# A change to a kernel

A Trainium2 kernel in raw Bass. Each change is traced through the code before it is run; then its result is given, and at the end why.

## The inputs

The reference program's inputs, by name, type and shape:

~~~text
L0_attn_X: float32 [1, 1024, 256]
L0_attn_Wq: float32 [256, 256]
L0_attn_Wk: float32 [256, 64]
L0_attn_Wv: float32 [256, 64]
L0_attn_Wo: float32 [256, 256]
L0_ffn_gate_weight: float32 [16, 256]
L0_ffn_expert_bias: float32 [16]
L0_ffn_gate_proj: float32 [16, 128, 256]
L0_ffn_up_proj: float32 [16, 128, 256]
L0_ffn_down_proj: float32 [16, 256, 128]
L0_ffn_shared_gate: float32 [128, 256]
L0_ffn_shared_up: float32 [128, 256]
L0_ffn_shared_down: float32 [256, 128]
L0_c: float32 [1, 256]
L0_wmod: float32 [256, 1536]
L1_attn_Wq: bfloat16 [4, 256, 256]
L1_attn_bq: bfloat16 [4, 256]
L1_attn_Wk: bfloat16 [4, 256, 256]
L1_attn_bk: bfloat16 [4, 256]
L1_attn_Wv: bfloat16 [4, 256, 256]
L1_attn_bv: bfloat16 [4, 256]
L1_attn_Wo: bfloat16 [4, 256, 256]
L1_attn_bo: bfloat16 [4, 256]
L1_ffn_gate_w: float32 [64, 256]
L1_ffn_gate_bias: float32 [64]
L1_ffn_w1: float32 [64, 64, 256]
L1_ffn_w2: float32 [64, 256, 64]
L1_ffn_shared_up: float32 [256, 256]
L1_ffn_shared_down: float32 [256, 256]
L1_c: float32 [1, 256]
L1_wmod: float32 [256, 1536]
~~~

## The kernel

This version passes the check below. Parts that the changes do not touch are left out, as marked.

~~~python
import concourse.bass as bass
from concourse import mybir
from concourse.alu_op_type import AluOpType as ALU
from contextlib import ExitStack
import itertools
import numpy as np
F32 = mybir.dt.float32
F32R = mybir.dt.float32r
BF16 = mybir.dt.bfloat16
I32 = mybir.dt.int32
ACT = mybir.ActivationFunctionType
AX = mybir.AxisListType
P = 128
T = 1024
D = 256
NJ = T // P
NC = D // P
HALF = 512
NH = T // HALF
BANKS = 8
EPS = 1e-5
HEADS, KV_HEADS, DH = 32, 8, 8
GQ = HEADS // KV_HEADS
QUAD = 32
M_HI, M_LO = 3 * DH, 3 * DH + 1
# ... lines 26 to 31 left out
class Order:
    def __init__(self, eng, sem):
        self.eng, self.sem, self.done, self.peak = eng, sem, 0, 0
    def mark(self, ins):
        ins.then_inc(self.sem, 1)
        self.done = self.done + 1
        return ins
    def settle(self):
        self.eng.wait_ge(self.sem, self.done)
# ... lines 41 to 43 left out
class Chip:
    def __init__(self, nc, ctx):
        self.nc, self.ctx = nc, ctx
        self.ps = ctx.enter_context(nc.psum_tensor("ps", [P, BANKS, HALF], F32))
        self.xT = self.sb("xT", [P, NC, T])
        self.h_hi = self.sb("h_hi", [P, NC, T], F32R)
        self.h_lo = self.sb("h_lo", [P, NC, T], F32R)
        self.ident = self.sb("ident", [P, P])
        self.mods = [self.sb(f"mod{i}", [P, 12]) for i in range(2)]
        self.part_sems = [self.sem("ln_" + s) for s in
# ... lines 54 to 58 left out
    def sem(self, name):
        return self.ctx.enter_context(self.nc.semaphore(name))
# ... lines 61 to 68 left out
class Modulation:
    loaded = False
    def __init__(self, nc, chip, ctx, layer, c_cols, wmod):
        n = f"mo{layer}_"
        self.nc, self.chip, self.mod, self.c_cols, self.wmod = nc, chip, chip.mods[layer], c_cols, wmod
# ... lines 74 to 77 left out
        self.raw = chip.sb(n + "raw", [P, 6 * NC], ctx=ctx)
        self.w_in, self.c_done, self.act_done, self.mm_done, self.kept, self.ready, self.order_sem = (
            chip.sem(n + s) for s in ("w_in", "c_in", "act", "mm", "kept", "ready", "ord"))
# ... lines 81 to 96 left out
    def keep(self, act, bank):
        act.wait_ge(self.mm_done, 1)
        self.nc.scalar.activation(self.raw[:], self.chip.ps[:, bank, 0:6 * NC], ACT.Copy).then_inc(self.kept, 1)
    def columns(self, dve, source, done):
        nc, tmp = self.nc, self.tmp
        order = Order(dve, self.order_sem)
# ... lines 103 to 115 left out
def first_load(nc, chip, x, ident, others, att):
    with ExitStack() as ctx:
        xt = chip.sb("x_tok", [P, NJ, D], ctx=ctx)
        x_in = [chip.sem(f"fl_x{i}") for i in range(NH)]
        id_in, turned = (chip.sem("fl_" + s) for s in ("id", "turned"))
# ... lines 121 to 152 left out
    def __init__(self, chip, ctx, name, xn=None, hf=None, pair=None):
# ... lines 154 to 170 left out
class NormPart:
    STATS, INVERT = 9, 2 + 3 * RSQRT_STEPS
    def __init__(self, nc, chip, tiles, layer, shift, scale, half, token_banks, back_banks, inverts=1):
        self.nc, self.chip, self.layer, self.shift, self.scale, self.half = nc, chip, layer, shift, scale, half
# ... lines 175 to 183 left out
        (self.tok_ready, self.rstd_ready, self.xn_act, self.xn_dve, self.back_ready,
         self.hi_ready, self.hf_ready, self.lo_ready, self.order_sem) = chip.part_sems
    def order(self, dve):
        order = Order(dve, self.order_sem)
# ... lines 188 to 234 left out
    def scale_dve(self, dve):
        for j in (2, 3):
            self.nc.vector.tensor_scalar(self.xn[:, j, :], self.tokens(j), self.mv[:, j, 0:1], self.rstd[:, j:j + 1],
                                         ALU.subtract, ALU.mult).then_inc(self.xn_dve, 1)
# ... lines 239 to 247 left out
    def finish_act(self, act):
        chip, nc = self.chip, self.nc
# ... lines 250 to 256 left out
        for c in range(NC):
            if c:
                act.wait_ge(self.hf_ready, self.k + 1)
            nc.scalar.activation(chip.h_hi[:, c, self.columns()], self.hf[:, c, :], ACT.Copy).then_inc(self.hi_ready, 1)
    def finish_scale(self, dve):
        chip, nc = self.chip, self.nc
# ... lines 263 to 268 left out
    def finish_low(self, dve):
        chip, nc = self.chip, self.nc
        for c in range(NC):
# ... lines 272 to 274 left out
            nc.vector.tensor_tensor(chip.h_lo[:, c, self.columns()], self.hf[:, c, :],
                                    chip.h_hi[:, c, self.columns()].bitcast(F32), ALU.subtract)\
                .then_inc(self.lo_ready, 1)
    def done(self, eng):
        eng.wait_ge(self.lo_ready, NC * self.k + NC)
# ... lines 280 to 314 left out
def three_parts(pe_out, nc, w_hi, w_lo, m_hi, m_lo, chunks, opens=True, closes=True):
    n = 3 * len(chunks)
    i = 0
    for k in chunks:
        for w, m in ((w_hi, m_hi), (w_hi, m_lo), (w_lo, m_hi)):
            last = nc.tensor.matmul(pe_out, w(k), m(k), start=(opens and i == 0), stop=(closes and i == n - 1))
            i += 1
    return last
class Attention0Weights:
    loaded = True
    def __init__(self, nc, chip, ctx, wq, wk, wv, output, rep_q, rep_k, lanes):
        self.nc = nc
        self.sources = (wq, 0, D), (wk, D, D + 64), (wv, D + 64, D + 128)
        self.constants = rep_q, rep_k, lanes
        self.raw = chip.sb("ap_w", [P, NC, D + 2 * 64], ctx=ctx)
        self.wd = [chip.sb(f"ap_wd{i}", [P, NC, 5, 2, 64], F32R, ctx) for i in range(2)]
        self.wv = [chip.sb(f"ap_wv{i}", [P, NC, 64], F32R, ctx) for i in range(2)]
        self.rk = output.out[:, 0:4, :].rearrange("p j (g n) -> p (j g) n", n=P)
        self.rk_r = chip.sb("ap_rk_r", [P, KV_HEADS, P], F32R, ctx)
        self.rq = chip.sb("ap_rq", [P, 2, P], ctx=ctx)
        self.lane = chip.sb("ap_lane", [P, 2], ctx=ctx)
        self.w_in, self.c_in, self.w_split, self.r_ready, self.v_zeroed, self.order_sem = (
            chip.sem("ap_" + s) for s in ("w", "c", "split", "r", "vz", "sord"))
    def load(self, sp):
        rep_q, rep_k, lanes = self.constants
        for w, a, b in self.sources:
            sp.dma_start(self.raw[:, :, a:b], w.rearrange("(k p) n -> p k n", p=P)).then_inc(self.w_in, 16)
# ... lines 342 to 344 left out
    def split(self, pool, repq_r, id_r, ident):
        nc, order = self.nc, Order(pool, self.order_sem)
        pool.wait_ge(self.w_in, 48)
        wide = [self.raw[:, k, 0:5 * 64].rearrange("p (t n) -> p t n", t=5).unsqueeze(2).to_broadcast([P, 5, 2, 64])
                for k in range(NC)]
        v = self.raw[:, :, 5 * 64:6 * 64]
        for k in range(NC):
            order.mark(nc.gpsimd.tensor_copy(self.wd[0][:, k], wide[k]))
        order.link(nc.gpsimd.tensor_copy(self.wv[0][:], v))
        for k in range(NC):
            order.mark(nc.gpsimd.tensor_tensor(self.wd[1][:, k], wide[k], self.wd[0][:, k].bitcast(F32),
                                               ALU.subtract))
        order.settle()
        nc.gpsimd.tensor_tensor(self.wv[1][:], v, self.wv[0][:].bitcast(F32), ALU.subtract)\
# ... lines 359 to 365 left out
class Attention0:
    loaded = True
    KREPS = 4
    def __init__(self, nc, chip, ctx, wq, wk, wv, output, rep_q, rep_k, lanes):
        self.nc, self.chip, self.output = nc, chip, output
        self.qT = chip.sb("a_qT", [P, 5, T], F32R, ctx)
        self.krep = chip.sb("a_krep", [P, self.KREPS, T], F32R, ctx)
        self.vall = chip.sb("a_vall", [P, KV_HEADS, NJ, QUAD], ctx=ctx)
        self.repq_r = chip.sb("a_repq_r", [P, 2, P], F32R, ctx)
        self.id_r = chip.sb("a_id_r", [P, P], F32R, ctx)
        self.kk = [chip.sb(f"a_kk{i}", [P, GQ, T], F32R, ctx) for i in range(2)]
        self.zeroed, self.kk_done = (chip.sem("a_" + s) for s in ("zeroed", "kk_done"))
        self.weights = Attention0Weights(nc, chip, ctx, wq, wk, wv, output, rep_q, rep_k, lanes)
    def clear_some(self, dve):
        self.nc.vector.memset(self.kk[0][:].bitcast(mybir.dt.uint32), 0).then_inc(self.zeroed, 1)
    def clear_rest(self, pool):
        self.nc.gpsimd.memset(self.vall[:], 0.0).then_inc(self.weights.v_zeroed, 1)
        self.nc.gpsimd.memset(self.kk[1][:].bitcast(mybir.dt.uint32), 0).then_inc(self.zeroed, 1)
        pool.wait_ge(self.weights.v_zeroed, 1)
        self.nc.gpsimd.memset(self.vall[:, :, :, DH:DH + 1], 1.0).then_inc(self.zeroed, 1)
    def load(self, sp):
        self.weights.load(sp)
        self.output.load(sp)
    def split(self, pool):
        self.weights.split(pool, self.repq_r, self.id_r, self.chip.ident)
        self.output.split(pool, self.nc.gpsimd)
# ... lines 392 to 398 stand in the diff
    SCALE = float(DH) ** -0.5
    BLOCKS, BLOCKS_Q = GQ * NJ, GQ * NH
    SCORE_BANKS, MAX_BANKS, MAX_SIZE, PVB = (0, 2), (4, 6), (2, 1), 7
    QA_STEP, QB_STEP, TURN_STEP = 3, 6, 4
    TURN_LAST, OUT_TURN, OUT_PRODUCTS = 3, 4, 6
    ao = att.output
    with ExitStack() as ctx:
        qT, krep, vall, repq_r, id_r, out, kk = att.qT, att.krep, att.vall, att.repq_r, att.id_r, att.output.out, att.kk
        weights = att.weights
        wd, wvp, rk_r, lane = weights.wd, weights.wv, weights.rk_r, weights.lane
        hi = chip.sb("ap_hi", [P, 2, HALF], F32R, ctx)
        qa = chip.sb("ac_qa", [P, 2, HALF], F32R, ctx)
        qb = chip.sb("ac_qb", [P, 2, HALF], F32R, ctx)
        probs = chip.sb("ac_p", [P, SLOTS, GQ, HALF], ctx=ctx)
        ot = chip.sb("ac_ot", [P, 2, HALF], ctx=ctx)
        part = chip.sb("ac_mxp", [P, 2, BLOCKS], ctx=ctx)
# ... lines 415 to 423 stand in the diff
            return u // NH, u % NH
        def head_of(pair, tile):
            return pair + 2 * tile
# ... lines 427 to 434 stand in the diff
        def s_take(key):
# ... lines 436 to 451 stand in the diff
                s_take(("rep", AT_KEYS[i]))
            if i in AT_JOB:
                s_take(("job", AT_JOB[i]))
        s_take(("qb", 0))
        for u in range(UNITS):
            for kt in range(STEPS):
                if kt == REP_STEP and u % NH == 0 and KREPS <= u // NH + 3 < KV_HEADS:
                    s_take(("rep", u // NH + 3))
                if kt == QA_STEP and u + 2 < UNITS:
                    s_take(("qa", u + 2))
                if kt == QB_STEP and u + 1 < UNITS:
                    s_take(("qb", u + 1))
                for pair in range(2):
                    s_take((u, kt, pair))
        m_place = {}
        def m_until(blocks):
            taken = []
            done = m_until.blocks
            while done < min(blocks, UNITS * BLOCKS):
                n = len(m_place)
                size = min(MAX_SIZE[n % 2], BLOCKS - done % BLOCKS)
                m_place[done] = n, size
                taken.append(done)
                done += size
# ... lines 476 to 488 stand in the diff
        def maxima_of(u):
# ... lines 490 to 495 stand in the diff
                n, slot, before, job = s_place[key]
                if before:
                    pe.wait_ge(score_free, before)
                if job:
                    pe.wait_ge(job_done, job)
                return SCORE_BANKS[slot]
            def m_bank(key):
                n, _ = m_place[key]
# ... lines 504 to 524 stand in the diff
                for j in range(NJ):
                    last = nc.tensor.transpose(ps[:, bank, j * width:(j + 1) * width],
                                               vT[:, j // 4, (j % 4) * P:(j % 4 + 1) * P],
                                               chip.ident[0:width, 0:width])
                last.then_inc(score_full, 1)
            def keys(g):
                bank = s_bank(("rep", g))
                if g == 0:
                    pe.wait_ge(weights.r_ready, 1)
                    pe.wait_ge(job_done, NH)
                for half in range(NH):
                    last = nc.tensor.matmul(ps[:, bank + half, :], rk_r[:, g, :],
                                            qT[:, 4, half * HALF:(half + 1) * HALF], start=True, stop=True)
# ... lines 538 to 544 stand in the diff
            def spread_q_max(u):
                g, qh = group_of(u)
                bank = s_bank(("qb", u))
                pe.wait_ge(m_ready, u + 1)
                nc.tensor.matmul(ps[:, bank, :], repq_r[:, g % 2, :], qT[:, g // 2, qh * HALF:(qh + 1) * HALF],
                                 start=True, stop=False)
                for q in range(4):
                    last = nc.tensor.matmul(ps[:, bank, q * P:(q + 1) * P], m4[:, u % 2, q, :], id_r[:],
                                            start=False, stop=(q == 3))
                last.then_inc(score_full, 1)
            def max_blocks(x):
                bank = m_bank(x)
                for i in range(m_place[x][1]):
                    u, p = divmod(x + i, BLOCKS)
                    g, qh = group_of(u)
                    j, pair, half, tile = p // BLOCKS_Q, p // (2 * NH) % 2, p // 2 % NH, p % 2
                    h, rows = head_of(pair, tile), tile_rows(tile)
                    if p == 0:
                        pe.wait_ge(score_free, s_place["qa", u][0] + 1)
                    if qh == 0 and j == 0 and half == 0:
                        pe.wait_ge(att.kk_done, g * GQ + 2 * pair + tile + 1)
                    last = nc.tensor.matmul(ps[:, bank + i, :], qa[rows, u % 2, j * P:(j + 1) * P],
                                            kk[g % 2][rows, h, half * HALF:(half + 1) * HALF], start=True, stop=True)
                last.then_inc(max_full, 1)
            def scores(u, kt, pair, first):
                bank = s_bank((u, kt, pair))
                if kt == 0 and pair == 0:
                    pe.wait_ge(score_free, s_place["qb", u][0] + 1)
                for tile in (first, 1 - first):
# ... lines 574 to 577 left out
                last.then_inc(score_full, 1)
            def values(step):
                if step < 0:
                    return
                u, kt = divmod(step, STEPS)
                pe.wait_ge(score_free, exps_done(u, kt))
                if kt == 0 and u:
                    pe.wait_ge(o_out, u)
                for h in range(GQ):
                    last = nc.tensor.matmul(ps[h * QUAD:(h + 1) * QUAD, PVB, :], vall[:, group_of(u)[0], kt, :],
                                            probs[:, step % SLOTS, h, :], start=(kt == 0), stop=(kt == STEPS - 1),
                                            skip_group_check=True)
                last.then_inc(pv_mm, 1)
            def turn(u):
                pe.wait_ge(o_out, u + 1)
                bank = m_bank(("turn", u))
                for q in range(4):
                    last = nc.tensor.transpose(ps[:, bank, q * P:(q + 1) * P], ot[:, u % 2, q * P:(q + 1) * P],
# ... lines 596 to 617 stand in the diff
                for kt in range(STEPS):
                    if kt == turn_step(u) and u:
                        turn(u - 1)
                    if kt == REP_STEP and ("rep", u // NH + 3) in s_place and u % NH == 0 and u // NH + 3 >= KREPS:
                        keys(u // NH + 3)
                    if kt == QA_STEP and u + 2 < UNITS:
                        spread_q(u + 2)
                    if kt == QB_STEP and u + 1 < UNITS:
                        spread_q_max(u + 1)
                    blocks = step_blocks[u, kt]
                    tile = 1
                    for x in blocks[0:1]:
                        max_blocks(x)
                        tile = (x + m_place[x][1] - 1) % 2
                    scores(u, kt, 0, 1 - tile)
                    for x in blocks[1:2]:
# ... lines 634 to 638 left out
                    if u == UNITS - 1 and kt == OUT_TURN:
                        pe.wait_ge(max_free, m_place["turn", u - 1][0] + 1)
# ... lines 641 to 643 left out
                    values(u * STEPS + kt - LAG)
            ao.done(pe, 0)
            norm.turn_in(pe)
            for step in range(UNITS * STEPS - LAG, UNITS * STEPS):
                values(step)
            turn(UNITS - 1)
        @block.scalar
        def _(act):
            def keep_q(dst, kind, u):
                n, slot, _, _ = s_place[kind, u]
                act.wait_ge(score_full, n + 1)
                nc.scalar.activation(dst[:, u % 2, :], ps[:, SCORE_BANKS[slot], :], ACT.Copy).then_inc(score_free, 1)
            def values_out(u):
                act.wait_ge(pv_mm, (u + 1) * STEPS)
                if u >= 2:
                    act.wait_ge(max_full, m_place["turn", u - 2][0] + 1)
                nc.scalar.activation(ot[:, u % 2, :], ps[:, PVB, :], ACT.Copy).then_inc(o_out, 1)
            def keep_hi(k):
# ... lines 662 to 669 stand in the diff
                if g >= KREPS:
                    act.wait_ge(att.kk_done, (g - KREPS + 1) * GQ)
                bank = SCORE_BANKS[slot]
                nc.scalar.activation(krep[:, g % KREPS, :].rearrange("p (h n) -> p h n", h=NH), ps[:, bank:bank + NH, :],
                                     ACT.Identity, bias=lane[:, 1:2]).then_inc(score_free, 1)
            def keep_v():
                n, slot, _, _ = s_place["v", 0]
                act.wait_ge(score_full, n + 1)
                bank = SCORE_BANKS[slot]
                nc.scalar.activation(vT, ps[0:KV_HEADS * DH, bank:bank + NH, :], ACT.Copy).then_inc(score_free, 1)
            def keep_v_turned():
                n, slot, _, _ = s_place["v turned", 0]
                act.wait_ge(score_full, n + 1)
                nc.scalar.activation(vall[:, :, :, 0:DH].rearrange("p g j d -> p j g d"),
# ... lines 684 to 694 stand in the diff
                    keep_v()
                if i == AT_V_TURNED:
# ... lines 697 to 704 stand in the diff
                    step = u * STEPS + kt
                    if kt == REP_STEP and ("rep", u // NH + 3) in s_place and u % NH == 0 and u // NH + 3 >= KREPS:
                        keep_keys(u // NH + 3)
                    if kt == QA_STEP and u + 2 < UNITS:
                        keep_q(qa, "qa", u + 2)
                    if kt == QB_STEP and u + 1 < UNITS:
                        keep_q(qb, "qb", u + 1)
                    if step >= SLOTS:
                        act.wait_ge(pv_mm, step - SLOTS + 1)
                    for pair in range(2):
                        n, slot, _, _ = s_place[u, kt, pair]
                        bank = SCORE_BANKS[slot]
                        act.wait_ge(score_full, n + 1)
                        nc.scalar.activation(probs[:, step % SLOTS, pair::2, :], ps[:, bank:bank + 2, :], ACT.Exp,
                                             scale=SCALE).then_inc(score_free, 1)
                    if kt == LAG - 1 and u:
# ... lines 721 to 723 left out
        def _(dve):
            order = Order(dve, order_sem)
            def join(k):
                t, half = JOBS[k]
                dve.wait_ge(score_free, s_place["job", k][0] + 1)
                nc.vector.scalar_tensor_tensor(qT[:, t, half * HALF:(half + 1) * HALF],
                                               hi[:, k % 2, :].bitcast(F32), lane[:, 0:1],
                                               ps[:, SCORE_BANKS[s_place["job", k][1]], :],
                                               ALU.mult, ALU.add).then_inc(job_done, 1)
            def find_max(x):
                u, p = divmod(x, BLOCKS)
# ... lines 735 to 737 left out
                dve.wait_ge(max_full, n + 1)
                nc.vector.tensor_reduce(flat[:, p:p + size], ps[:, bank:bank + size, :], AX.X, ALU.max)\
                    .then_inc(max_free, 1)
                if p + size == BLOCKS:
                    split_max(u, n + 1)
            def split_max(u, found):
                dve.wait_ge(max_free, found)
# ... lines 745 to 747 left out
                if u >= 2:
                    dve.wait_ge(score_full, s_place["qb", u - 2][0] + 1)
                by_pair = m4q[:, u % 2].rearrange("p q (t h) r -> p q h t r", t=2)
                negated = nm[:, u % 2].rearrange("p j (h t) -> p j h t", t=2)
                hi = by_pair[:, :, :, :, M_HI]
                order.link(nc.vector.tensor_copy(hi, negated))
                nc.vector.tensor_tensor(by_pair[:, :, :, :, M_LO], negated, hi.bitcast(F32), ALU.subtract)\
                    .then_inc(m_ready, 1)
            def outputs(u):
                g, qh = group_of(u)
                n, _ = m_place["turn", u]
                dve.wait_ge(max_full, n + 1)
                turned = ps[:, MAX_BANKS[n % 2], :].rearrange("p (q h r) -> p q h r", q=4, h=GQ)
                order.link(nc.vector.reciprocal(rinv[:, u % 2], turned[:, :, :, DH]))
                cols = out[:, qh * 4:(qh + 1) * 4, g * (GQ * DH):(g + 1) * (GQ * DH)]
                nc.vector.tensor_tensor(cols.rearrange("p q (h d) -> p q h d", h=GQ), turned[:, :, :, 0:DH],
                                        rinv[:, u % 2].unsqueeze(3).to_broadcast([P, 4, GQ, DH]), ALU.mult)\
# ... lines 765 to 776 stand in the diff
                        outputs(u - 1)
                    for x in step_blocks[u, kt]:
                        find_max(x)
            ao.keep_hi(dve, nc.vector.tensor_copy, 0, T_BANKS)
            ao.keep_lo(dve, 0, T_BANKS)
            ao.residual(dve, 0, M_BANKS)
            norm.stats(dve)
# ... lines 784 to 792 stand in the diff
                for h in (0, 2, 1, 3):
                    rows = slice(h * QUAD, (h + 1) * QUAD)
                    nc.gpsimd.tensor_copy(kk[g % 2][rows, h, :], krep[rows, g % KREPS, :]).then_inc(att.kk_done, 1)
class Attention0Output:
    def __init__(self, nc, chip, ctx, wo):
        self.nc, self.chip, self.wo = nc, chip, wo
        self.out = chip.sb("a_out", [P, NJ, D], ctx=ctx)
        self.w_hi, self.w_lo = (chip.sb("ao_w" + s, [P, NC, D], F32R, ctx)[:] for s in "hl")
        self.hf = chip.sb("ao_hf", [P, NC, HALF], ctx=ctx)
        self.w_raw = self.hf[:, 0, :].rearrange("p (k n) -> p k n", k=NC)
        self.w_in, self.w_split, self.turned, self.hi_done, self.lo_done, self.mm, self.added, self.order_sem = (
            chip.sem("ao_" + s) for s in ("wi", "ws", "turned", "hi", "lo", "mm", "add", "ord"))
    def load(self, sp):
        sp.dma_start(self.w_raw, self.wo.rearrange("(k p) n -> p k n", p=P)).then_inc(self.w_in, 16)
    def split(self, eng, ops):
        order = Order(eng, self.order_sem)
        eng.wait_ge(self.w_in, 16)
        order.link(ops.tensor_copy(self.w_hi, self.w_raw))
        ops.tensor_tensor(self.w_lo, self.w_raw, self.w_hi.bitcast(F32), ALU.subtract).then_inc(self.w_split, 1)
    def columns(self, half):
        return slice(half * HALF, (half + 1) * HALF)
# ... lines 814 to 819 left out
    def keep_hi(self, eng, copy, half, banks):
        for c in range(NC):
            eng.wait_ge(self.turned, half * NC + c + 1)
            copy(self.chip.h_hi[:, c, self.columns(half)], self.chip.ps[:, banks[c], :]).then_inc(self.hi_done, 1)
    def keep_lo(self, dve, half, banks):
        for c in range(NC):
            dve.wait_ge(self.hi_done, half * NC + c + 1)
            self.nc.vector.tensor_tensor(self.chip.h_lo[:, c, self.columns(half)], self.chip.ps[:, banks[c], :],
                                         self.chip.h_hi[:, c, self.columns(half)].bitcast(F32), ALU.subtract)\
                .then_inc(self.lo_done, 1)
    def product(self, pe, half, c, banks):
        cols = self.columns(half)
        pe.wait_ge(self.w_split, 1)
        pe.wait_ge(self.lo_done, (half + 1) * NC)
        three_parts(self.chip.ps[:, banks[c], :], self.nc,
                    lambda k: self.w_hi[:, k, c * P:(c + 1) * P], lambda k: self.w_lo[:, k, c * P:(c + 1) * P],
                    lambda k: self.chip.h_hi[:, k, cols], lambda k: self.chip.h_lo[:, k, cols],
                    range(NC)).then_inc(self.mm, 1)
    def residual(self, dve, half, banks):
        for c in range(NC):
            cols = self.columns(half)
            dve.wait_ge(self.mm, half * NC + c + 1)
            self.nc.vector.scalar_tensor_tensor(self.chip.xT[:, c, cols], self.chip.ps[:, banks[c], :],
                                                mod_col(self.chip, 0, 2, c), self.chip.xT[:, c, cols],
                                                ALU.mult, ALU.add).then_inc(self.added, 1)
    def done(self, eng, half):
        eng.wait_ge(self.added, (half + 1) * NC)
def attention0_output(nc, chip, ao, parts, beside, exp, T_BANKS, M_BANKS):
    with nc.Block() as block:
# ... lines 849 to 876 left out
        def _(act):
            ao.keep_hi(act, lambda dst, src: nc.scalar.activation(dst, src, ACT.Copy), 1, T_BANKS)
# ... lines 879 to 881 left out
class Router:
    loaded = False
    BANK = 6
    def __init__(self, nc, chip, ctx, tag, gate_w, gate_b, tri, n_experts, n_groups, top_groups, top_k, scaling):
        self.nc, self.chip, self.sources, E, G = nc, chip, (gate_w, gate_b, tri), n_experts, n_groups
# ... lines 887 to 890 left out
        self.raw, self.hi, self.lo = sb("w", [P, NC, E]), sb("wh", [P, NC, E], F32R), sb("wl", [P, NC, E], F32R)
        self.bias, self.tri = sb("b", [P, E]), sb("tri", [P, G, G])
        (self.w_in, self.b_in, self.w_split, self.split_order, self.logit_mm, self.sig_done, self.score_turned,
         self.bias_added, self.kept, self.cw_ready, self.turned, self.ready, self.order_sem) = (
            chip.sem(n + s) for s in ("w", "b", "ws", "so", "lg", "sg", "st", "ba", "kp", "cwr", "tu", "rdy", "ord"))
        self.name = n
    def extend(self, ctx):
        chip, E, G = self.chip, self.E, self.G
# ... lines 899 to 909 left out
    def load(self, sp):
        gate_w, gate_b, tri = self.sources
        E, G = self.E, self.G
        sp.dma_start(self.raw[:], gate_w.rearrange("(k p) n -> p k n", p=P)).then_inc(self.w_in, 16)
        sp.dma_start(self.bias[:], gate_b.rearrange("(a e) -> a e", a=1).to_broadcast([P, E])).then_inc(self.b_in, 16)
        sp.dma_start(self.tri[:], tri[:, 0:G, 0:G]).then_inc(self.b_in, 16)
    def split(self, pool):
        order = Order(pool, self.split_order)
        pool.wait_ge(self.w_in, 16)
        order.link(self.nc.gpsimd.tensor_copy(self.hi[:], self.raw[:]))
        self.nc.gpsimd.tensor_tensor(self.lo[:], self.raw[:], self.hi[:].bitcast(F32), ALU.subtract)\
            .then_inc(self.w_split, 1)
    def logits(self, pe, half):
        chip, E = self.chip, self.E
        pe.wait_ge(self.w_split, 1)
        cols = slice(half * HALF, (half + 1) * HALF)
        three_parts(chip.ps[0:E, self.BANK + half, :], self.nc,
# ... lines 927 to 953 left out
    def choose(self, dve, between):
# ... lines 955 to 960 left out
        order = Order(dve, self.order_sem)
# ... lines 962 to 971 left out
        for lv in range(1, len(top)):
            hi, lo = top[lv - 1][0], top[lv - 1][1]
# ... lines 974 to 1027 left out
        for half in range(NH):
# ... lines 1029 to 1031 left out
class Experts:
    loaded = False
    RAWS, CWS = 2, 4
    def __init__(self, nc, chip, ctx, tag, source, gated, n_plain, n_experts, slots, lag, looped, early, turn_after,
                 tail_ups, tail_downs, hold=None):
        self.nc, self.chip, self.source, self.gated = nc, chip, source, gated
# ... lines 1038 to 1048 left out
        self.raw = [chip.sb(f"{n}raw{i}", [P, self.wall], ctx=ctx) for i in range(self.RAWS)]
# ... lines 1050 to 1054 left out
        self.zero = chip.sb(n + "zero", [P, 1], ctx=ctx)
        self.w_in = [chip.sem(f"{n}win{i}") for i in range(self.RAWS)]
        self.w_split, self.down_mm, self.order_sem = (chip.sem(n + s) for s in ("ws", "dm", "po"))
# ... lines 1058 to 1061 left out
    def up_index(self, e, half):
        NP, first = self.n_plain, self.n_units - self.tail_ups
# ... lines 1064 to 1068 left out
    def down_index(self, d, half):
        NP, first = self.n_plain, self.n_units - self.tail_downs
# ... lines 1071 to 1081 left out
    def load_unit(self, sp, e, i, pos):
        slot, _ = self.place(i, pos, self.RAWS)
        if pos >= self.RAWS:
            sp.wait_ge(self.w_split, e - (self.RAWS - 1))
        sp.dma_start(self.raw[slot][:], self.source[e]).then_inc(self.w_in[slot], 16)
    def split_unit(self, pool, order, e, i, pos):
        nc = self.nc
        raw_slot, round_ = self.place(i, pos, self.RAWS)
        slot, _ = self.place(i, pos, self.slots)
        raw, w_hi, w_lo = self.raw[raw_slot], self.w_hi[slot], self.w_lo[slot]
# ... lines 1092 to 1098 left out
        nc.gpsimd.tensor_tensor(w_lo[:], raw[:], w_hi[:].bitcast(F32), ALU.subtract).then_inc(self.w_split, 1)
# ... lines 1100 to 1105 left out
    def split(self, pool):
        order = Order(pool, self.order_sem)
# ... lines 1108 to 1110 left out
def experts(nc, chip, tag, exp, layer, router, begun, next_parts, beside=(), mod=None, out=None, a=None):
    NP, LAG, S, PRE, STATIC, CWS = exp.n_plain, exp.lag, exp.slots, exp.ahead, exp.static, exp.CWS
# ... lines 1113 to 1117 left out
    with ExitStack() as ctx:
# ... lines 1119 to 1128 left out
        first_mm, up_mm, a_done, t_done, hf_done, hh_done, hl_done, cw_out, added = (
            chip.sem(n + s) for s in ("fm", "um", "a", "t", "hf", "hh", "hl", "cwo", "add"))
        cw_in = [chip.sem(f"{n}cwi{i}") for i in range(CWS)]
        if out is not None:
            turned, kept, kept_dve, stored = (chip.sem("s_" + s) for s in ("turned", "kept", "kd", "stored"))
            dst = out.rearrange("a (j p) d -> p (a j) d", p=P)
        block = ctx.enter_context(nc.Block())
        def load_weights(sp, c, i, pos):
            slot, _ = exp.place(i, pos, CWS, NP)
            if pos - NP >= CWS:
                sp.wait_ge(hf_done, c * 2 - (2 * (NP + CWS) - 2))
            if gated:
                sp.dma_start(cwb[:, slot].rearrange("p h n -> p (h n)"), cw_dram[c - NP].unsqueeze(0).to_broadcast([P, T]))\
                    .then_inc(cw_in[slot], 32)
            else:
                for k in range(2):
                    sp.dma_start(cwb[k * 64:(k + 1) * 64, slot].rearrange("p h n -> p (h n)"),
                                 cw_dram[c * 2 + (k - 2 * NP)].unsqueeze(0).to_broadcast([64, T])).then_inc(cw_in[slot], 16)
# ... lines 1147 to 1160 left out
        def _(sp):
            for e in range(exp.early + exp.RAWS, PRE + 1):
                exp.load_unit(sp, e, 0, e)
            for half in range(NH):
                cols = slice(half * HALF, (half + 1) * HALF)
                sp.wait_ge(router.ready, half + 1)
                sp.dma_start(cw_dram[:, cols], router.cwT[:, cols]).then_inc(cw_out, 16)
# ... lines 1168 to 1192 left out
        def low_part(eng, op, v, ring, source, hl_free):
            eng.wait_ge(hh_done, v + 1)
            if hl_free:
                eng.wait_ge(down_mm, v - (RINGS - 1))
            op(hl[:, ring, :], source, hh[:, ring, :].bitcast(F32), ALU.subtract).then_inc(hl_done, 1)
        @block.gpsimd
        def _(pool):
            order = Order(pool, exp.order_sem)
# ... lines 1201 to 1215 left out
        def _(pe):
            def up_of(e, slot, half, u, parity, waits):
                cols = slice(half * HALF, (half + 1) * HALF)
# ... lines 1219 to 1231 left out
            def down_of(slot, half, v, ring, first=False, last=False):
# ... lines 1233 to 1240 left out
                for c in range(NC):
                    mm = product(c, w_hi, hl, False, last)
                mm.then_inc(down_mm, 1)
# ... lines 1244 to 1288 left out
            if TU:
                first, second = n_units - 2, n_units - 1
# ... lines 1291 to 1318 left out
        def _(act):
            def up_values(u, slot, half, parity, a_waits, t_waits, t_free):
# ... lines 1321 to 1326 left out
                if not gated:
# ... lines 1328 to 1330 left out
                    nc.scalar.activation(t[:, slot, half, :], a[:, parity, :], ACT.Square).then_inc(t_done, 1)
# ... lines 1332 to 1334 left out
            def high_part(v, ring, source, wait_on, count, hh_free):
# ... lines 1336 to 1338 left out
                nc.scalar.activation(hh[:, ring, :], source, ACT.Copy).then_inc(hh_done, 1)
# ... lines 1340 to 1391 left out
            if TU:
                first, second = n_units - 2, n_units - 1
# ... lines 1394 to 1405 left out
            else:
# ... lines 1407 to 1412 left out
                for half, i in ((0, 0), (0, 1), (1, 1)):
                    act.wait_ge(turned, half * 2 + i + 1)
                    nc.scalar.activation(*out_tile(half, i), ACT.Copy).then_inc(kept, 1)
        @block.vector
        def _(dve):
            def gate(u, slot, half, parity, t_waits, t_free):
# ... lines 1419 to 1438 left out
            def low(d, half):
                v = exp.down_index(d, half)
                low_part(dve, nc.vector.tensor_tensor, v, v % RINGS, hf[:, v % RINGS, :], v >= RINGS)
# ... lines 1442 to 1452 left out
            def residual(half):
                d, cols = exp.down_index(n_units - 1, half), slice(half * HALF, (half + 1) * HALF)
# ... lines 1455 to 1487 left out
            if TU:
                first, second = n_units - 2, n_units - 1
# ... lines 1490 to 1529 left out
class Attention1Weights:
    loaded = False
    SCALE = float(D) ** -0.5
    def __init__(self, nc, chip, ctx, matrices, biases):
        self.nc, self.matrices, self.biases = nc, matrices, biases
        self.raw = chip.sb("b_wraw", [P, 4, NC, D], BF16, ctx)
        self.b_raw = chip.sb("b_braw", [P, 4, LAYERS, NC], BF16, ctx)
        self.w = chip.sb("b_w", [P, 2, NC, D], F32R, ctx)
        self.w_in, self.vo_in, self.b_in, self.w_ready = (chip.sem("b_" + s) for s in ("win", "voin", "bin", "wok"))
# ... lines 1539 to 1551 left out
    def split(self, pool):
        pool.wait_ge(self.w_in, 32)
        self.nc.gpsimd.tensor_copy(self.w[:, 1], self.raw[:, 1]).then_inc(self.w_ready, 1)
        self.nc.gpsimd.tensor_scalar(self.w[:, 0], self.raw[:, 0], self.SCALE, None, ALU.mult).then_inc(self.w_ready, 1)
def attention1(nc, chip, weights, before, after, router, exp, qk):
    ps = chip.ps
# ... lines 1558 to 1560 left out
    T_BANK, O_BANK = 4, 6
    FOLD_STEP = 4
    FIRST, SECOND = 0, 2
    SLOTS = 3
    with ExitStack() as ctx:
# ... lines 1566 to 1584 left out
        (bv_ready, vo_mm, vo_hi_done, vo_lo_done, b_ready, pj_mm, pj_hi, pj_lo, v_mm, v_his, v_los, s_mm, s_max, s_exp,
         s_norm, t_mm, t_hi, t_lo, o_mm, o_hi, o_lo, osem) = (
            chip.sem("b_" + s) for s in names)
# ... lines 1588 to 1613 left out
        def _(pe):
# ... lines 1615 to 1645 left out
            def layer(i, last_layer):
# ... lines 1647 to 1670 left out
                def values(half, c, first=0, last=NJ):
# ... lines 1672 to 1680 left out
                    mm = three_parts(ps[:, O_BANK + c, :], nc,
                                     lambda k: v_hi[:, k, cc], lambda k: v_lo[:, k, cc],
                                     lambda k: pt_hi[:, k, halfcols(half)], lambda k: pt_lo[:, k, halfcols(half)],
                                     chunks, opens=(first == 0), closes=(last == NJ))
                    if last == NJ:
                        mm.then_inc(o_mm, 1)
# ... lines 1687 to 1736 left out
        def _(act):
            def take_weights(m, scale, sem):
                nc.scalar.activation(w[:, m], w_raw[:, m], ACT.Copy, scale=scale).then_inc(sem, 1)
# ... lines 1740 to 1748 left out
            def keep_v(half, i):
                for bank in range(2):
                    act.wait_ge(v_mm, i * VB + (half * 2 + bank + 1))
                    j = half * 4 + bank * 2
                    nc.scalar.activation(v_hi[:, j:j + 2, :], ps[:, T_BANK + bank, :].rearrange("p (j d) -> p j d", j=2),
                                         ACT.Copy).then_inc(v_his, 1)
            def layer(i, last_layer):
# ... lines 1756 to 1762 left out
                def keep_turned(j):
                    act.wait_ge(t_mm, i * NJ + (j + 1))
                    nc.scalar.activation(pt_hi[:, :, j * P:(j + 1) * P],
                                         ps[:, T_BANK:T_BANK + 2, :].rearrange("p b (k q) -> p (b k) q", q=P),
                                         ACT.Copy).then_inc(t_hi, 1)
# ... lines 1768 to 1813 left out
        def _(dve):
            order = Order(dve, osem)
            MARKS = NJ
            def low(dst, psum, bias, hi, sem):
                nc.vector.scalar_tensor_tensor(dst, psum, bias, hi.bitcast(F32), ALU.add, ALU.subtract)\
                    .then_inc(sem, 1)
# ... lines 1820 to 1824 left out
            def keep_v(half, i):
                for bank in range(2):
                    dve.wait_ge(v_his, i * VB + (half * 2 + bank + 1))
                    j = half * 4 + bank * 2
                    nc.vector.tensor_tensor(v_lo[:, j:j + 2, :], ps[:, T_BANK + bank, :].rearrange("p (j d) -> p j d", j=2),
                                            v_hi[:, j:j + 2, :].bitcast(F32), ALU.subtract).then_inc(v_los, 1)
            def low_fold(i, bank):
                dve.wait_ge(vo_hi_done, i + 1)
                nc.vector.tensor_tensor(vo_lo[:].rearrange("p k n -> p (k n)"), ps[:, bank, :],
                                        vo_hi[:].rearrange("p k n -> p (k n)").bitcast(F32), ALU.subtract)                    .then_inc(vo_lo_done, 1)
# ... lines 1835 to 1844 left out
            def layer(i, last_layer):
# ... lines 1846 to 1860 left out
                def low_turned(j):
                    dve.wait_ge(t_hi, i * NJ + (j + 1))
                    cols = slice(j * P, (j + 1) * P)
                    nc.vector.tensor_tensor(pt_lo[:, :, cols],
                                            ps[:, T_BANK:T_BANK + 2, :].rearrange("p b (k q) -> p (b k) q", q=P),
                                            pt_hi[:, :, cols].bitcast(F32), ALU.subtract).then_inc(t_lo, 1)
# ... lines 1867 to 1938 left out
def two_adaln_layers_kernel(nc: bass.Bass, x, c0, wmod0, wq0, wk0, wv0, wo0, router0, router_bias0, experts0,
                            c1, wmod1, wq1, bq1, wk1, bk1, wv1, bv1, wo1, bo1, router1, router_bias1, experts1,
                            ident, rep_q, rep_k, lanes, tri, out):
    with ExitStack() as ctx:
        chip = Chip(nc, ctx)
        with ExitStack() as stage:
# ... lines 1945 to 1947 left out
            with ExitStack() as inner:
                att = Attention0(nc, chip, inner, wq0, wk0, wv0, output, rep_q, rep_k, lanes)
# ... lines 1950 to 1997 left out
def gated_weights(gate, up, down, s_gate, s_up, s_down):
    def first(a, s):
        a = np.concatenate([s[None], a])
        return a.transpose(0, 2, 1).reshape(len(a), NC, P, P).transpose(0, 2, 1, 3).reshape(len(a), P, NC * P)
    last = np.concatenate([s_down[None], down]).transpose(0, 2, 1)
# ... lines 2003 to 2009 left out
def kernel(**inputs):
# ... lines 2011 to 2013 left out
    cols = lambda v: v.reshape(NC, P).T
# ... lines 2015 to 2036 left out
~~~

## The check

Each version is built for the chip and then run in the instruction-level simulator with its race detector on. The run must end, and the outputs must be finite and agree with the reference within bounds. A version can fail by a data race, a semaphore race, a deadlock, NaN or inf, wrong values, a read of memory that it has not written, or a refusal by the build. The simulator fills memory that was never written with NaN and refuses most reads of bytes that still belong to an earlier tile.

## Change 1, to the kernel above

~~~diff
--- before.py
+++ after.py
@@ -392,7 +392,7 @@
 def attention0_heads(nc, chip, att, norm, T_BANKS, M_BANKS):
     ps = chip.ps
     UNITS, STEPS = KV_HEADS * NH, NJ
-    LEAD = 10
+    LEAD_FIRST, LEAD = 3, 10
     KREPS = att.KREPS
     REP_STEP = 1
     SLOTS, LAG = 4, 2
@@ -415,9 +415,11 @@
         nm = chip.sb("ac_nm", [P, 2, 4, GQ], ctx=ctx)
         m4 = chip.sb("ac_m4", [P, 2, 4, P], F32R, ctx)
         rinv = chip.sb("ac_ri", [P, 2, 4, GQ], ctx=ctx)
-        (score_full, score_free, max_full, max_free, m_ready, pv_mm, o_out, zeroed, job_done, order_sem) = (
-            chip.sem("ac_" + s) for s in ("sful", "sfre", "mful", "mfre", "mrdy", "pv", "out", "zero", "job", "ord"))
+        (score_full, score_free, max_full, max_free, m_ready, pv_mm, o_out, zeroed, job_done, job_low, order_sem) = (
+            chip.sem("ac_" + s) for s in ("sful", "sfre", "mful", "mfre", "mrdy", "pv", "out", "zero", "job", "jlow", "ord"))
         vT = probs[0:KV_HEADS * DH, SLOTS - 1, 0:2, :]
+        def raw(k):
+            return probs[D // 4:P, 0, k % 2, :]
         m4q = m4[:].rearrange("p u q (h r) -> p u q h r", h=GQ)
         block = ctx.enter_context(nc.Block())
         def group_of(u):
@@ -427,8 +429,10 @@
         def tile_rows(tile):
             return slice(tile * 2 * QUAD, (tile + 1) * 2 * QUAD)
         JOBS = [(t, half) for t in (4, 0, 1, 2, 3) for half in range(NH)]
-        AT_Q, AT_V, AT_V_TURNED = 0, 2, 6
-        AT_KEYS, AT_JOB = {4: 1, 12: 2, 18: 3}, {8: 4, 10: 5, 14: 6, 16: 7, 20: 8, 22: 9}
+        FIRST_JOBS = 2 * NH
+        AT_Q, AT_V, AT_V_TURNED = 0, 1, 5
+        AT_KEYS = {4: 1, 20: 2, 21: 3}
+        AT_JOB = {7: 4, 9: 5, 11: 6, 13: 7, 15: 8, 17: 9}
         s_place = {}
         s_last = [0, 0]
         s_job = [0, 0]
@@ -436,16 +440,15 @@
             n = len(s_place)
             s_place[key] = n, n % 2, s_last[n % 2], s_job[n % 2]
             s_last[n % 2] = n + 1
-            s_job[n % 2] = key[1] + 1 if key[0] == "job" else 0
-        for k in range(2 * NH):
+            s_job[n % 2] = key[1] + 1 if key[0] == "job" and key[1] < FIRST_JOBS else 0
+        for k in range(FIRST_JOBS):
             s_take(("job", k))
         s_take(("rep", 0))
         s_take(("qa", 0))
-        for i in range(max(AT_JOB) + 1):
+        s_take(("v", 0))
+        for i in range(max(AT_KEYS) + 1):
             if i == AT_Q:
                 s_take(("qa", 1))
-            if i == AT_V:
-                s_take(("v", 0))
             if i == AT_V_TURNED:
                 s_take(("v turned", 0))
             if i in AT_KEYS:
@@ -476,13 +479,14 @@
             m_until.blocks = done
             return taken
         m_until.blocks = 0
-        lead_blocks = m_until(BLOCKS + LEAD)
+        lead_blocks = m_until(BLOCKS + LEAD_FIRST)
         step_blocks = {}
         for u in range(UNITS):
             for kt in range(STEPS):
                 if kt == TURN_STEP and u:
                     m_place["turn", u - 1] = len(m_place), 1
-                step_blocks[u, kt] = m_until(BLOCKS + LEAD + GQ * (u * STEPS + kt + 1))
+                lead = LEAD if u else LEAD_FIRST + (LEAD - LEAD_FIRST) * (kt + 1) // STEPS
+                step_blocks[u, kt] = m_until(BLOCKS + lead + GQ * (u * STEPS + kt + 1))
         m_place["turn", UNITS - 1] = len(m_place), 1
         def turn_step(u):
             return TURN_LAST if u == UNITS - 1 else TURN_STEP
@@ -490,6 +494,11 @@
             return max(n for x, (n, _) in m_place.items() if isinstance(x, int) and x // BLOCKS == u) + 1
         def exps_done(u, kt):
             return s_place[u, kt, 1][0] + 1
+        def job_of(eng, k):
+            if k < FIRST_JOBS:
+                eng.wait_ge(job_done, k + 1)
+            else:
+                eng.wait_ge(job_low, k - FIRST_JOBS + 1)
         @block.tensor
         def _(pe):
             def s_bank(key):
@@ -504,21 +513,24 @@
                 if n >= 2:
                     pe.wait_ge(max_free, n - 1)
                 return MAX_BANKS[n % 2]
-            def job(k):
+            def job(k, first=0, last=NC):
                 t, half = JOBS[k]
                 cols = slice(half * HALF, (half + 1) * HALF)
-                three_parts(ps[:, s_bank(("job", k)), :], nc,
-                            lambda k: wd[0][:, k, t, :, :], lambda k: wd[1][:, k, t, :, :],
-                            lambda k: chip.h_hi[:, k, cols], lambda k: chip.h_lo[:, k, cols],
-                            range(NC)).then_inc(score_full, 1)
-            def values_weights():
-                bank = s_bank(("v", 0))
-                for half in range(NH):
-                    cols = slice(half * HALF, (half + 1) * HALF)
-                    last = three_parts(ps[0:KV_HEADS * DH, bank + half, :], nc,
-                                       lambda k: wvp[0][:, k, :], lambda k: wvp[1][:, k, :],
-                                       lambda k: chip.h_hi[:, k, cols], lambda k: chip.h_lo[:, k, cols], range(NC))
-                last.then_inc(score_full, 1)
+                bank = s_bank(("job", k)) if first == 0 else SCORE_BANKS[s_place["job", k][1]]
+                mm = three_parts(ps[:, bank, :], nc,
+                                 lambda k: wd[0][:, k, t, :, :], lambda k: wd[1][:, k, t, :, :],
+                                 lambda k: chip.h_hi[:, k, cols], lambda k: chip.h_lo[:, k, cols],
+                                 range(first, last), opens=(first == 0), closes=(last == NC))
+                if last == NC:
+                    mm.then_inc(score_full, 1)
+            def values_weights(half):
+                bank = SCORE_BANKS[s_place["v", 0][1]] if half else s_bank(("v", 0))
+                cols = slice(half * HALF, (half + 1) * HALF)
+                last = three_parts(ps[0:KV_HEADS * DH, bank + half, :], nc,
+                                   lambda k: wvp[0][:, k, :], lambda k: wvp[1][:, k, :],
+                                   lambda k: chip.h_hi[:, k, cols], lambda k: chip.h_lo[:, k, cols], range(NC))
+                if half:
+                    last.then_inc(score_full, 1)
             def values_turned():
                 bank, width = s_bank(("v turned", 0)), KV_HEADS * DH
                 pe.wait_ge(score_free, s_place["v", 0][0] + 1)
@@ -538,7 +550,7 @@
                 last.then_inc(score_full, 1)
             def spread_q(u):
                 g, qh = group_of(u)
-                pe.wait_ge(job_done, NH + (g // 2) * NH + qh + 1)
+                job_of(pe, NH + (g // 2) * NH + qh)
                 nc.tensor.matmul(ps[:, s_bank(("qa", u)), :], repq_r[:, g % 2, :],
                                  qT[:, g // 2, qh * HALF:(qh + 1) * HALF], start=True, stop=True)\
                     .then_inc(score_full, 1)
@@ -596,22 +608,25 @@
                                                chip.ident[:])
                 last.then_inc(max_full, 1)
             pe.wait_ge(weights.w_split, 1)
-            for k in range(2 * NH):
+            for k in range(FIRST_JOBS):
                 job(k)
             keys(0)
             spread_q(0)
+            values_weights(0)
             for i, x in enumerate(lead_blocks):
                 max_blocks(x)
+                if i == AT_V:
+                    values_weights(1)
                 if i == AT_Q:
                     spread_q(1)
-                if i == AT_V:
-                    values_weights()
                 if i == AT_V_TURNED:
                     values_turned()
                 if i in AT_KEYS:
                     keys(AT_KEYS[i])
                 if i in AT_JOB:
-                    job(AT_JOB[i])
+                    job(AT_JOB[i], 0, 1)
+                if i - 1 in AT_JOB:
+                    job(AT_JOB[i - 1], 1, NC)
             pe.wait_ge(zeroed, 1)
             spread_q_max(0)
             for u in range(UNITS):
@@ -662,8 +677,16 @@
                 n, slot, _, _ = s_place["job", k]
                 act.wait_ge(score_full, n + 1)
                 if k >= 2:
-                    act.wait_ge(job_done, k - 1)
-                nc.scalar.activation(hi[:, k % 2, :], ps[:, SCORE_BANKS[slot], :], ACT.Copy).then_inc(score_free, 1)
+                    job_of(act, k - 2)
+                bank = SCORE_BANKS[slot]
+                if k < FIRST_JOBS:
+                    nc.scalar.activation(hi[:, k % 2, :], ps[:, bank, :], ACT.Copy).then_inc(score_free, 1)
+                    return
+                t, half = JOBS[k]
+                cols = slice(half * HALF, (half + 1) * HALF)
+                nc.scalar.activation(hi[D // 4:P, k % 2, :], ps[D // 4:P, bank, :], ACT.Copy)
+                nc.scalar.activation(raw(k), ps[D // 4:P, bank, :], ACT.Copy)
+                nc.scalar.activation(qT[0:D // 4, t, cols], ps[0:D // 4, bank, :], ACT.Copy).then_inc(score_free, 1)
             def keep_keys(g):
                 n, slot, _, _ = s_place["rep", g]
                 act.wait_ge(score_full, n + 1)
@@ -684,11 +707,11 @@
                                      ps[:, SCORE_BANKS[slot], :].rearrange("p (j g d) -> p j g d", j=NJ, g=KV_HEADS),
                                      ACT.Copy).then_inc(score_free, 1)
             chip.warm_up(ACT.Exp)
-            for k in range(2 * NH):
+            for k in range(FIRST_JOBS):
                 keep_hi(k)
             keep_keys(0)
             keep_q(qa, "qa", 0)
-            for i in range(max(AT_JOB) + 1):
+            for i in range(max(AT_KEYS) + 1):
                 if i == AT_Q:
                     keep_q(qa, "qa", 1)
                 if i == AT_V:
@@ -697,8 +720,9 @@
                     keep_v_turned()
                 if i in AT_KEYS:
                     keep_keys(AT_KEYS[i])
-                if i in AT_JOB:
-                    keep_hi(AT_JOB[i])
+                if i - 1 in AT_JOB:
+                    keep_hi(AT_JOB[i - 1])
+            job_of(act, len(JOBS) - 1)
             keep_q(qb, "qb", 0)
             for u in range(UNITS):
                 for kt in range(STEPS):
@@ -765,12 +789,10 @@
                     .then_inc(max_free, 1)
             nc.vector.memset(m4[:].bitcast(mybir.dt.uint32), 0).then_inc(zeroed, 1)
             dve.wait_ge(zeroed, 1)
-            for k in range(2 * NH):
+            for k in range(FIRST_JOBS):
                 join(k)
-            for i, x in enumerate(lead_blocks):
+            for x in lead_blocks:
                 find_max(x)
-                if i in AT_JOB:
-                    join(AT_JOB[i])
             for u in range(UNITS):
                 for kt in range(STEPS):
                     if kt == turn_step(u) and u:
@@ -784,9 +806,19 @@
             outputs(UNITS - 1)
         @block.gpsimd
         def _(pool):
+            def low(k):
+                t, half = JOBS[k]
+                pool.wait_ge(score_free, s_place["job", k][0] + 1)
+                nc.gpsimd.tensor_tensor(qT[D // 4:P, t, half * HALF:(half + 1) * HALF], raw(k),
+                                        hi[D // 4:P, k % 2, :].bitcast(F32), ALU.subtract).then_inc(job_low, 1)
             pool.wait_ge(att.zeroed, 3)
             for g in range(KV_HEADS):
                 pool.wait_ge(score_free, s_place["rep", g][0] + 1)
+                if g == 2:
+                    pool.wait_ge(att.kk_done, 2 * GQ)
+                    for k in range(FIRST_JOBS, len(JOBS)):
+                        low(k)
+                    job_of(pool, len(JOBS) - 1)
                 if g >= 2:
                     pool.wait_ge(max_free, maxima_of((g - 1) * NH - 1))
                     pool.wait_ge(score_free, exps_done((g - 1) * NH - 1, STEPS - 1))
~~~

### Trace

1. The diff, in order.
- LEAD_FIRST = 3 is added. The lead blocks now run to BLOCKS + 3, and the lead grows over unit 0.
- Semaphore job_low is added. raw(k) is probs[64:128, 0, k % 2, :].
- FIRST_JOBS = 4. AT_V = 1, AT_V_TURNED = 5, AT_KEYS = {4:1, 20:2, 21:3}, AT_JOB = {7:4, 9:5, 11:6, 13:7, 15:8, 17:9}.
- s_take of "v" moves ahead of the lead loop. s_job counts only jobs 0 to 3.
- job_of picks job_done or job_low.
- On PE, job(k) is cut into chunk 0 and chunk 1, and values_weights into two halves (score banks 0 to 3).
- On ACT, keep_hi for k >= 4 writes hi, raw and the low rows of qT. The calls move to i - 1 in AT_JOB, and a wait on the last job comes before qb 0.
- On DVE, join is dropped for jobs 4 to 9.
- On Pool, low(k) for jobs 4 to 9 is added inside the g == 2 trip.

2. Lead length. BLOCKS = 4*8 = 32 and the limit is 35. Sizes alternate 2, 1: entries 0..19 cover 30 blocks, entry 20 covers 2, entry 21 covers 1, and entry 22 covers 2. That is 23 entries, i = 0..22. The last key index 21 and the last second chunk, i = 18, both fall inside, and ACT's range(22) reaches 21. Every job and key gets issued.

3. Placements. job 0..3 are n = 0..3, rep 0 = 4, qa 0 = 5, v = 6, qa 1 = 7, rep 1 = 8, v turned = 9. Jobs 4..9 are n = 10..15, rep 2 = 16, rep 3 = 17, qb 0 = 18. Slots alternate n % 2, on banks 0/1 and 2/3.

4. Does a split job mix with another group in its bank? Job 4 opens at i = 7 in bank 0 and closes at i = 8. Only the `max_blocks` call of i = 8, in banks 4 and 5, comes between.

5. The two halves of v use banks 0 and 1. The first calls s_bank for n = 6, which waits score_free >= 5 (rep 0 kept). The second half, at i = 1, reuses the claim. The halves are in different banks, so neither start clears the other.

6. Order of counts around v. PE issues spread_q(1) at i = 0 and values_weights(1) at i = 1, so qa 1 makes score_full 7 and v makes it 8. ACT takes qa 1 first, waiting for 8, then v, waiting for 7. Both waits hold only after both results are complete. ACT's releases, however, come as qa 1 -> score_free 7 and v -> 8, the reverse of the places.

7. Who depends on v's release? keys(1) (n = 8, slot 0) waits for score_free >= s_last = 7, which the qa 1 copy meets. Its matmuls write banks 0 and 1, which keep_v reads. Between them PE does max_blocks for i = 2, 3, 4, whose waits concern max_free and kk_done. None of these waits includes keep_v. This order is therefore not guaranteed: a possible data race, though in time the copy follows qa 1's directly while PE works through several blocks paced by DVE. values_turned asks for 7 explicitly, but its s_bank (n = 9, previous user n = 7) waits for 8, which covers vT.

8. Are raw and hi free when written? raw uses rows 64..127 of probs slot 0, while vT uses rows 0..63 of slot 3. The first Exp into slot 0 comes after job_of(act, 9), which is job_low >= 6, so every read by low is then past. hi for k = 4 waits job_done >= 3 and for k = 5 job_done >= 4, the joins of jobs 2 and 3. Both are met.

9. Operands. low on Pool reads raw and hi in SBUF at start partition 64 and writes qT in SBUF. No PSUM operand is involved, which the Trainium skill's PSUM page requires of GpSimd. ACT copies rows from 64 and from 0 out of PSUM, which it may read.

10. Who meets keep_hi's wait at k = 6? AT_JOB has 11:6, so ACT calls keep_hi(6) at i = 12. It runs `job_of(act, k - 2)` with k - 2 = 4. Since 4 is not below FIRST_JOBS, the wait is job_low >= 4 - 4 + 1 = 1. Only low(4), on Pool, makes that increment.

11. When does Pool reach low(4)? The loop runs `pool.wait_ge(score_free, s_place["rep", g][0] + 1)` before `if g == 2:`. Trip g = 0 waits for 5 and trip g = 1 for 9, both reachable. Trip g = 2 waits for 16 + 1 = 17 first; low(4) lies behind that wait in the same program.

12. Can score_free reach 17? It is incremented by ACT only; join and low merely wait on it. By i = 12 ACT has kept jobs 0..3, rep 0, qa 0, qa 1, rep 1, v, v turned, job 4 and job 5, which gives 12. The next increment is at the end of keep_hi(6), behind job_low >= 1. keep_keys(2), the seventeenth, stands at i = 20 on the same queue. ACT waits for Pool at job_low 1, and Pool waits for ACT at score_free 17 while it stands at 12.

13. Could another engine break the cycle? DVE no longer joins jobs 4 to 9, and its work does not touch job_low. PE increments score_full, not score_free. PE stops as well: job 8 (n = 14) needs score_free 13. None of these waits depends on timing, so the cycle closes on every schedule.

14. Weighing. Two faults stand. The keys(1) write against keep_v's read in banks 0 and 1 lacks an ordering wait and lies earlier in the program, but its accesses are likely far apart in time. The circular wait between keep_hi(6) and Pool's g = 2 trip is certain. The forecast is a hang, with a reported data race as the main alternative.

Verdict before the run: it deadlocks (chance of passing: 3 in 100).

### Result

The version failed with a data race.

~~~text
PsumBankConflict: PSUM bank conflict (core 0): PE WRITE(ps) and the earlier Activation READ(ps) both use PSUM bank 0, partitions 0-31, and nothing orders them: the earlier instruction is Activation instruction #20 and engine PE is only synchronized with Activation instructions through #19.
Prior Instruction I-3100 : ACT Activation wait:S[ac_sful]>=7 out=[dt.float32@ac_p_set+6144:[[8192, 64], [1, 1024]]] in=[dt.float32@ps_set:[[4096, 64], [1, 1024]], 0, 1, 0] func=ActivationFunctionType.Copy  update:S[ac_sfre]++1
Current Instruction I-405 :  PE Matmult wait:S[ac_sfre]>=7 out=[dt.float32@ps_set:[[4096, 128], [1, 512]]] in=[dt.float32r@a_qT_set+4096:[[5120, 128], [1, 512]], dt.float32r@ap_rk_r_set+128:[[1024, 128], [1, 128]]] start_tensor_calc=True stop_tensor_calc=True tile_size=(128, 128) tile_position=(0, 0) 
~~~

## Trying a fix

Step 7 found this: I-405 is `keys(1)`, released by ac_sfre 7 from the qa 1 copy, while I-3100, `keep_v`, reads bank 0. Taking "v" after qa 1 restores matching places and releases. Steps 10 to 13's cycle is also cured, with the `low` calls ahead of Pool's count-17 wait.

~~~diff
--- before.py
+++ after.py
@@ -446,8 +446,9 @@
         s_take(("rep", 0))
         s_take(("qa", 0))
-        s_take(("v", 0))
         for i in range(max(AT_KEYS) + 1):
             if i == AT_Q:
                 s_take(("qa", 1))
+            if i == AT_V:
+                s_take(("v", 0))
             if i == AT_V_TURNED:
                 s_take(("v turned", 0))
@@ -814,5 +815,4 @@
             pool.wait_ge(att.zeroed, 3)
             for g in range(KV_HEADS):
-                pool.wait_ge(score_free, s_place["rep", g][0] + 1)
                 if g == 2:
                     pool.wait_ge(att.kk_done, 2 * GQ)
@@ -820,4 +820,5 @@
                         low(k)
                     job_of(pool, len(JOBS) - 1)
+                pool.wait_ge(score_free, s_place["rep", g][0] + 1)
                 if g >= 2:
                     pool.wait_ge(max_free, maxima_of((g - 1) * NH - 1))
~~~

Now qa 1 is place 6 in bank 0 and v place 7 in banks 2 and 3, so `values_weights(0)` waits for 6, `keys(1)` for 7 and `values_turned` for 8, each the true release. Pool runs `low(4)` at score_free 11, which frees `keep_hi(6)`, and reaches the wait for 17 afterwards. The remaining risk is the unit 0 lead: step (0, 2) takes four entries, and the lines that issue them are left out. Passing is likely. Chance of passing: 82 in 100.

The patched version passed the check.

The run confirms that the reported race is gone and that no hang follows; the patched version was not run on a chip. It cures both faults, though no run tested either hunk alone. One wait is later: `values_weights(0)` now waits for the qa 0 copy, count 6 instead of 5. The forecast's "the lines that issue them are left out" is too wide: `for x in blocks[0:1]:` and `for x in blocks[1:2]:` are printed. What issues the third and fourth entries of step (0, 2) is not, so for them only the run speaks.

## Why change 1 failed

The deciding rule comes from the code: where nothing else orders the two accesses, a wait on a shared count must be at least the position of the needed release in ACT's order. Before the change, "v" was taken, issued and kept after qa 1, so places and releases agreed.

The second fault's rule: a wait must not stand ahead of work on its own queue that the awaited increment needs. Before, DVE's `join` did that work, with no wait on Pool.

On a chip the order is equally missing. The PSUM skill page says a TensorE write meeting a ScalarE read in one bank and quadrant raises an error and spoils the read; an early write could also replace v. Whether timing brings them together is not run.

The trace in hindsight. Steps 6 and 7 found the reported pair. Step 14 went wrong: it set the race below the hang because its accesses "are likely far apart in time". The check needs no overlap in time; its message objects that "nothing orders them".

The order of events was printed. `AT_KEYS = {4: 1, ...}` puts `keys(1)` at i = 4, while the blocked `keep_hi(6)` comes at i = 12. The missing order is fixed by the counts, so it is no less certain than the hang, and PE reaches it first.

The second fault, steps 10 to 13, recounts correctly, but this hang is not run in the failing version. The patched version does not have it, because the `score_free` wait now stands after the `low` loop.

To carry over. When a change moves the places, the issues or the keeps of results that share one release semaphore, list the consumer's actual increments beside the place numbers and check every `s_bank` wait against them. Rank a missing order by where the program first reaches it, without discounting it for likely distance in time.
